# A change to a kernel

A Trainium2 kernel in raw Bass. Each change is traced through the code before it is run; then its result is given, and at the end why.

## The inputs

From the reference program:

~~~python
kernel_name = 'mk_xattn_ffn_d4_seqx_r8_63d3e1'
~~~

The reference program's inputs, by name, type and shape:

~~~text
x: float32 [16, 56, 256]
ctx_512: float32 [16, 1500, 64]
L0_xattn_Wq: float32 [2048, 256]
L0_xattn_w_kc_q: float32 [16, 128, 192]
L0_xattn_w_kc_kv: float32 [16, 128, 64]
L0_xattn_W_qr: float32 [16, 192, 64]
L0_xattn_W_kr: float32 [16, 64, 64]
L0_xattn_Wo: float32 [256, 2048]
L0_ffn_gate_w: float32 [32, 256]
L0_ffn_Wg: float32 [32, 256, 96]
L0_ffn_Wu: float32 [32, 256, 96]
L0_ffn_Wd: float32 [32, 96, 256]
L0_ffn_cWg: float32 [16, 256, 128]
L0_ffn_cWu: float32 [16, 256, 128]
L0_ffn_cWd: float32 [16, 128, 256]
L1_xattn_Wq: float32 [2048, 256]
L1_xattn_w_kc_q: float32 [16, 128, 192]
L1_xattn_w_kc_kv: float32 [16, 128, 64]
L1_xattn_W_qr: float32 [16, 192, 64]
L1_xattn_W_kr: float32 [16, 64, 64]
L1_xattn_Wo: float32 [256, 2048]
L1_ffn_gate_w: float32 [256, 32]
L1_ffn_w_gate: float32 [32, 256, 96]
L1_ffn_w_up: float32 [32, 256, 96]
L1_ffn_w_down: float32 [32, 96, 256]
L2_xattn_Wq: float32 [256, 256]
L2_xattn_Wkv_expand: float32 [512, 64]
L2_xattn_Wout: float32 [256, 256]
L2_ffn_gate_w: float32 [1024, 256]
L2_ffn_up_w: float32 [1024, 256]
L2_ffn_down_w: float32 [256, 1024]
L3_xattn_Wq: float32 [2048, 256]
L3_xattn_w_kc_q: float32 [16, 128, 192]
L3_xattn_w_kc_kv: float32 [16, 128, 64]
L3_xattn_W_qr: float32 [16, 192, 64]
L3_xattn_W_kr: float32 [16, 64, 64]
L3_xattn_Wo: float32 [256, 2048]
L3_ffn_w_gate: float32 [1024, 256]
L3_ffn_w_up: float32 [1024, 256]
L3_ffn_w_down: float32 [256, 1024]
~~~

## The kernel

This version passes the check below. Parts that the changes do not touch are left out, as marked.

~~~python
from contextlib import ExitStack
import concourse.bass as bass
from concourse import mybir
F32 = mybir.dt.float32
F32R = mybir.dt.float32r
BF16 = mybir.dt.bfloat16
U32 = mybir.dt.uint32
ALU = mybir.AluOpType
ACT = mybir.ActivationFunctionType
AX = mybir.AxisListType
B, S, D = 16, 56, 256
T = B * S
NT = T // 128
H = 16
DC = 64
L = 1500
KC = 12
KP = L // KC
HN = T // 2
NB = HN // S
# ... lines 21 to 26 stand in the diff
        self.sem, self.base = sem, 0
    def at(self, n):
        return n + self.base
class Core:
    def __init__(self, nc, ctx):
        self.nc, self.ctx, self.counts = nc, ctx, {}
    def count(self, name):
        if name not in self.counts:
            self.counts[name] = Count(self.ctx.enter_context(self.nc.semaphore(name)))
        return self.counts[name]
def arrays_of(nc, ctx, tag):
    def sb(name, shape, dt=F32):
        return ctx.enter_context(nc.sbuf_tensor(f"{tag}_{name}", shape, dt))
    def ps(name, shape, dt=F32):
        return ctx.enter_context(nc.psum_tensor(f"{tag}_{name}", shape, dt))
    return sb, ps
def start(K, ins):
    nc = K.nc
    loaded = K.count("start_loaded")
    with nc.Block() as block:
        @block.sync
        def _(sp):
            sp.dma_start(K.x[:, :, :], ins["x"].rearrange("(t p) d -> p t d", p=128)).then_inc(loaded.sem, 16)
            sp.dma_start(K.ident[:, :], ins["ident"]).then_inc(loaded.sem, 16)
            sp.dma_start(K.identb[:, :], ins["identb"]).then_inc(loaded.sem, 16)
def finish(K, out):
    nc = K.nc
    stored = K.count("finish_stored")
# ... lines 55 to 59 left out
def rope_keys(K, ins):
    nc = K.nc
    tables, loaded = K.count("rk_tables"), [K.count(f"rk_loaded{u}") for u in range(2)]
    coss, sins, roped, turned, vkept, thigh = (K.count(f"rk_{n}") for n in ("coss", "sins", "roped", "turned", "vkept", "thigh"))
    tlow = K.count("rk_tlow")
    stored_v, stored_t = [K.count(f"rk_stored_v{u}") for u in range(2)], [K.count(f"rk_stored_t{u}") for u in range(2)]
    started = K.count("start_loaded")
    STEPS = B // 2
    HD = DC // 2
    with ExitStack() as ctx:
        sb, ps = arrays_of(nc, ctx, "rk")
        kn = sb("kn", [KP, 2, 2, KC * DC])
        kc, ks = sb("kc", [KP, 2, KC, 2, DC]), sb("ks", [KP, 2, KC, 2, DC])
        cos, sin = sb("cos", [KP, KC * DC]), sb("sin", [KP, KC * DC])
        vn = sb("vn", [KP, 2, 2, KC * DC])
        th, tl = sb("th", [128, 2, L], F32R), sb("tl", [128, 2, L], F32R)
        pt = ps("pt", [128, 2, 3, 512])
        nat = ins["kn"].rearrange("(i t) p n -> p i t n", t=2)
        vdram = K.v_dram.rearrange("(i t) p n -> p i t n", t=2)
# ... lines 79 to 82 left out
            return a.rearrange("p c t d -> p t c d")
        with nc.Block() as block:
            @block.sync
            def _(sp):
# ... lines 87 to 99 stand in the diff
                with eng.Fori(1, STEPS // 2) as j:
                    for u in range(2):
                        step(j * 2 + u, u, j, False)
            @block.gpsimd
# ... lines 104 to 110 stand in the diff
                        for t in range(2):
                            last = nc.gpsimd.tensor_tensor(ks[:, u, :, t, to:to + HD], chunks(kn[:, u])[:, t, :, of:of + HD],
                                                           sin[:, :].rearrange("p (c d) -> p c d", d=DC)[:, :, to:to + HD], ALU.mult)
                        last.then_inc(sins.sem, 1)
                loops(pool, step)
            @block.vector
# ... lines 117 to 123 stand in the diff
                    nc.vector.tensor_tensor(by_batch(kc[:, u]), chunks(kn[:, u]),
                                            cos[:, None, :].to_broadcast([KP, 2, KC * DC]).rearrange("p t (c d) -> p t c d", d=DC), ALU.mult).then_inc(coss.sem, 1)
                    dve.wait_ge(coss.sem, coss.at(i + 1))
                    dve.wait_ge(sins.sem, sins.at((i + 1) * 2))
# ... lines 128 to 134 stand in the diff
                        dve.wait_ge(stored_t[u].sem, stored_t[u].at(j * 32))
                    nc.vector.tensor_tensor(tl[:, u, :].rearrange("p (g n) -> p g n", g=3), pt[:, u, :, 0:4 * KP],
                                            th[:, u, :].bitcast(F32).rearrange("p (g n) -> p g n", g=3), ALU.subtract).then_inc(tlow.sem, 1)
                loops(dve, step)
            @block.tensor
            def _(pe):
                pe.wait_ge(started.sem, started.at(48))
                def step(i, u, j, fresh):
# ... lines 143 to 145 left out
                    for c in range(KC):
                        at = (c % 4) * KP
                        last = nc.tensor.transpose(pt[:, u, c // 4, at:at + KP], kc[:, u, c, :, :].rearrange("p t d -> p (t d)"), K.ident[0:KP, 0:KP])
# ... lines 149 to 151 left out
            def _(act):
                def step(i, u, j, fresh):
                    act.wait_ge(turned.sem, turned.at(i + 1))
                    if not fresh:
# ... lines 156 to 169 stand in the diff
        self.K = K
        self.stat, self.aggr, self.std, self.rstd, self.normed, self.vareps = (K.count(f"ln_{n}") for n in (
            "stat", "aggr", "std", "rstd", "normed", "vareps"))
        sb, _ = arrays_of(K.nc, ctx, f"norm{self.stat.base}")
        self.st, self.mv = sb("st", [128, NT, 6]), sb("mv", [128, NT, 2])
        self.sd, self.rs = sb("sd", [128, NT]), sb("rs", [128, NT])
    def vector(self, dve):
        nc, K = self.K.nc, self.K
# ... lines 178 to 186 left out
        nc.vector.reciprocal(self.rs[:, :], self.sd[:, :]).then_inc(rstd.sem, 1)
        dve.wait_ge(rstd.sem, rstd.at(1))
        for t in range(NT):
            nc.vector.tensor_scalar(K.xn[:, t, :], K.x[:, t, :], self.mv[:, t, 0:1], self.rs[:, t:t + 1],
                                    ALU.subtract, ALU.mult).then_inc(normed.sem, 1)
# ... lines 192 to 197 left out
def layernorm(K, plain, split, norm=True):
    nc = K.nc
    turned, copied, lowed = (K.count(f"ln_{n}") for n in ("turned", "copied", "lowed"))
    copies = plain + split
    with ExitStack() as ctx:
        sb, ps = arrays_of(nc, ctx, f"ln{turned.base}_{K.count('ln_stat').base}")
        tp = ps("tp", [128, NT, 512])
        own = Norm(K, ctx) if norm else None
        with nc.Block() as block:
# ... lines 207 to 225 left out
            def _(pe):
                for t in range(NT if copies else 0):
                    if own is not None:
                        pe.wait_ge(own.normed.sem, own.normed.at(t + 1))
# ... lines 230 to 242 left out
        last = nc.vector.tensor_tensor(K.Al[:, 2 * g + a].rearrange("p c z d -> p z c d"), have[:, a],
                                       K.Ah[:, 2 * g + a].bitcast(F32).rearrange("p c z d -> p z c d"), ALU.subtract)
    return last
FOLD_LOADS = (("wqr", "wkr"), ("kckv", "wo"), ("kcq",), ("wq",))
def fold_weights(K, layer, side):
# ... lines 248 to 250 left out
    return {name: side.enter_context(nc.sbuf_tensor(f"fold{layer}_{name}", shape, F32, side="right")) for name, shape in shapes}
def load_fold_weights(K, ins, layer, weights, sp, k):
    loaded = K.count(f"fold_loaded{layer}")
    for name in FOLD_LOADS[k]:
        dims = " ".join("abcd"[:len(weights[name].shape) - 1])
        sp.dma_start(weights[name][:].rearrange(f"p {dims} -> p ({dims})"), ins[f"{name}{layer}"]).then_inc(loaded.sem, 16)
def fold_mla(K, layer, weights, rope):
    nc = K.nc
    loaded, made, kept = K.count(f"fold_loaded{layer}"), K.count("fold_made"), K.count("fold_kept")
    high = K.count("fold_high")
    with ExitStack() as ctx:
        sb, ps = arrays_of(nc, ctx, f"fold{layer}")
        wqr, wkr, kckv, wo, kcq, wq = (weights[name] for name in ("wqr", "wkr", "kckv", "wo", "kcq", "wq"))
        F = K.F if rope else sb("F", [CQ, H, 2, DC])
        G = sb("G", [128, H, DC])
        bank = ps("bank", [128, 8, 512])
        norm = Norm(K, ctx)
        n_groups = 8 + (H if rope else 8)
        with nc.Block() as block:
            @block.tensor
            def _(pe):
                pe.wait_ge(loaded.sem, loaded.at(96))
# ... lines 273 to 347 left out
def fold_mha(K, ins):
    nc = K.nc
    HD = D // H
    loaded, made, kept = K.count("fold_loaded2"), K.count("fold_made"), K.count("fold_kept")
    high = K.count("fold_high")
    with ExitStack() as ctx:
        sb, ps = arrays_of(nc, ctx, "fold2")
        norm = Norm(K, ctx)
        wq, wk, wv, wout = sb("wq", [HD, H, D]), sb("wk", [HD, H, DC]), sb("wv", [HD, H, DC]), sb("wout", [HD, H, D])
        bank = ps("bank", [128, 8, 512])
# ... lines 358 to 398 left out
def queries(K, qT, ahead=None):
    nc = K.nc
    made, kept = K.count("q_made"), [K.count("q_kept0"), K.count("q_kept1")]
    with ExitStack() as ctx:
        sb, ps = arrays_of(nc, ctx, f"q{made.base}")
        bank = ps("bank", [128, 4, 2, 512])
        with nc.Block() as block:
# ... lines 406 to 410 left out
            def _(dve):
                for a in range(1, H // 2, 2):
                    dve.wait_ge(made.sem, made.at(a + 1))
                    nc.vector.tensor_copy(qT[:, a, :].rearrange("p (n s) -> p n s", n=2), bank[:, a % 4, :, 0:HN]).then_inc(kept[1].sem, 1)
            @block.scalar
            def _(act):
                for a in range(0, H // 2, 2):
                    act.wait_ge(made.sem, made.at(a + 1))
                    nc.scalar.copy(qT[:, a, :].rearrange("p (n s) -> p n s", n=2), bank[:, a % 4, :, 0:HN]).then_inc(kept[0].sem, 1)
# ... lines 420 to 432 left out
def rope_queries(K, ins, qT):
    nc = K.nc
    tabled, big, bigs, roped = (K.count(f"rq_{n}") for n in ("tabled", "big", "bigs", "roped"))
    made, kept = K.count("q_made"), K.count("rq_kept")
    with ExitStack() as ctx:
        sb, ps = arrays_of(nc, ctx, "rq")
# ... lines 439 to 441 left out
        bank = ps("bank", [128, 2, 2, 512])
        out = ps("out", [128, 2, 2, 512])
        with nc.Block() as block:
# ... lines 445 to 471 left out
            def _(dve):
                dve.wait_ge(tabled.sem, tabled.at(16))
                for h in range(H):
                    if h >= 2:
                        dve.wait_ge(roped.sem, roped.at(2 * (h - 1)))
                    for k, (z, t) in enumerate(((0, 0), (0, 3), (1, 1), (1, 2))):
                        dve.wait_ge(big.sem, big.at(2 * h + z + 1))
                        nc.vector.tensor_tensor(prod[:, h % 2, t, :].rearrange("p (n s) -> p n s", n=2), bank[0:CQ, z, :, 0:HN],
                                                tab[:, t, :].rearrange("p (n s) -> p n s", n=2), ALU.mult).then_inc(bigs.sem, 1)
# ... lines 481 to 489 left out
            def _(act):
                for a in range(H // 2):
                    act.wait_ge(made.sem, made.at(2 * a + 2))
                    nc.scalar.copy(qT[:, a, :].rearrange("p (n s) -> p n s", n=2), out[:, a % 2, :, 0:HN]).then_inc(kept.sem, 1)
# ... lines 494 to 498 left out
class Keys:
    def __init__(self, K, layer, side):
        self.K = K
        def sb(name, shape, dt=F32R):
            return side.enter_context(K.nc.sbuf_tensor(f"keys{layer}_{name}", shape, dt, side="right"))
        self.kr, self.kh, self.kl = (sb(n, [128, 2, L]) for n in ("kr", "kh", "kl"))
        self.v = sb("v", [KP, 2, KC, DC], F32)
        self.krld, self.kld, self.vld = ([K.count(f"at_{n}{u}") for u in range(2)] for n in ("krld", "kld", "vld"))
    def half(self, sp, part, rows, b, u, landed):
        for z in range(2):
            sp.dma_start(part[64 * z:64 * z + 64, u, :].bitcast(F32), rows[bass.ds(b, 1), :, :].rearrange("i p n -> p (i n)")).then_inc(landed.sem, 16)
    def load_rounded(self, sp, b, u):
        self.half(sp, self.kr, self.K.th_dram, b, u, self.krld[u])
    def load_keys(self, sp, b, u):
        self.half(sp, self.kh, self.K.th_dram, b, u, self.kld[u])
        self.half(sp, self.kl, self.K.tl_dram, b, u, self.kld[u])
    def load_values(self, sp, b, u):
        sp.dma_start(self.v[:, u, :, :].rearrange("p c d -> p (c d)"),
                     self.K.v_dram[bass.ds(b, 1), :, :].rearrange("i p n -> p (i n)")).then_inc(self.vld[u].sem, 16)
    def load_first(self, sp):
        self.load_rounded(sp, 0, 0)
        self.load_keys(sp, 0, 0)
        self.load_values(sp, 0, 0)
        self.load_rounded(sp, 1, 1)
        self.load_keys(sp, 1, 1)
# ... lines 524 to 554 stand in the diff
            with eng.Fori(1, B // 2 - 1) as j:
                for u in range(2):
                    step(j * 2 + u, u, j)
            for u in range(2):
                step(B - 2 + u, u, B // 2 - 1)
        def early(b, n):
            return isinstance(b, int) and b < n
        def late(b, n):
            return isinstance(b, int) and b >= n
        def of_batch(a, b):
            return a[:, :, bass.ds(b * S, S)]
        def by_head(a):
            return a.rearrange("p (a s) -> p a s", s=S)
        with nc.Block() as block:
            @block.sync
            def _(sp):
                def step(b, u, j):
                    if not early(b, 1) and not late(b, B - 1):
                        sp.wait_ge(scored.sem, scored.at(b * KC))
                        keys.load_keys(sp, b + 1, 1 - u)
                    if not late(b, B - 2):
                        sp.wait_ge(maxed.sem, maxed.at((b + 1) * MP))
                        keys.load_rounded(sp, b + 2, u)
                    if not early(b, 1) and not late(b, B - 1):
                        sp.wait_ge(valued.sem, valued.at(b * KC))
                        keys.load_values(sp, b + 1, 1 - u)
                if not loaded_first:
                    keys.load_first(sp)
# ... lines 583 to 591 stand in the diff
                low(0, 0)
                def step(b, u, j):
                    for i in range(PAIRS):
                        slot = 2 * ((u + i // 2) % 2) + i % 2
                        pool.wait_ge(exped.sem, exped.at(b * KC + 2 * i + 2))
                        if i % 2 == 0 and not (early(b, 1) and i // 2 < 2):
# ... lines 598 to 604 stand in the diff
                            nc.gpsimd.tensor_tensor(pp[:, slot - 1, :, :], pp[:, slot - 1, :, :], pp[:, slot, :, :], ALU.add).then_inc(quaded.sem, 1)
                loops(pool, step)
            @block.tensor
            def _(pe):
# ... lines 609 to 647 stand in the diff
                        pe.wait_ge(vld[u].sem, vld[u].at((j + 1) * 16))
                        if not early(b, 1):
                            pe.wait_ge(kept.sem, kept.at(b))
                    pe.wait_ge(exped.sem, exped.at(b * KC + c + 1))
                    for z in range(2):
                        last = nc.tensor.matmul(cx[64 * z:64 * z + 64, 0, 0:W], v[:, u, c, :], p[:, c % SLOTS, z, :], start=c == 0, stop=c == KC - 1)
                    last.then_inc(valued.sem, 1)
                def total(b, u, i):
                    pe.wait_ge(quaded.sem, quaded.at(b * QUADS + i + 1))
                    for z in range(2):
# ... lines 658 to 709 stand in the diff
                        if not (early(b, 1) and c < SLOTS):
                            act.wait_ge(valued.sem, valued.at(b * KC + c - SLOTS + 1))
# ... lines 712 to 725 stand in the diff
                    nc.vector.tensor_reduce(mx3[:, u, at:at + 1], pm[0:PW, m % 2, 0:MW], AX.X, ALU.max).then_inc(maxread.sem, 1)
                def combine(b, u):
# ... lines 728 to 775 stand in the diff
        kld[u].base += B // 2 * 64
        vld[u].base += B // 2 * 16
def project(K, ahead=None):
    nc = K.nc
    made, added = K.count("pr_made"), K.count("pr_added")
    with ExitStack() as ctx:
        sb, ps = arrays_of(nc, ctx, f"pr{made.base}")
        bank = ps("bank", [128, 4, 512])
# ... lines 784 to 804 left out
def attend_causal(K, ins, qT):
    nc = K.nc
    consts, padded, qcopied, vcopied, scored, masked, topped, shifted, exped, summed, recip, normed, turned, kept, valued, stored = (
        K.count(f"ca_{n}") for n in ("consts", "padded", "qcopied", "vcopied", "scored", "masked", "topped", "shifted", "exped", "summed",
                                     "recip", "normed", "turned", "kept", "valued", "stored"))
    latld = K.count("ca_latld")
    NA, PW, W = H // 4, 2 * S, H // 2 * S
    HALVES = (0, 64)
    with ExitStack() as ctx:
        sb, ps = arrays_of(nc, ctx, "ca")
# ... lines 815 to 820 left out
        sc = ps("sc", [128, 2, 2, 512])
# ... lines 822 to 825 left out
        def by_head(a):
            return a.rearrange("p (a s) -> p a s", s=S)
        with nc.Block() as block:
            @block.sync
            def _(sp):
# ... lines 831 to 834 left out
                for at in HALVES:
                    sp.dma_start(lat[at:at + S, :, at:at + DC], ins["lat"].rearrange("b s d -> s b d")).then_inc(latld.sem, 16)
            @block.gpsimd
            def _(pool):
# ... lines 839 to 843 left out
                def queries_of(b, u):
                    if not is_first(b, 2):
                        pool.wait_ge(scored.sem, scored.at(b - 1))
                    nc.gpsimd.tensor_copy(by_head(q[:, u, :]), qT[:, :, bass.ds(b * S, S)]).then_inc(qcopied.sem, 1)
                    nc.gpsimd.tensor_copy(k[:, u, None, :], latT[:, bass.ds(b, 1), :]).then_inc(qcopied.sem, 1)
                def values_of(b, u):
                    if not is_first(b, 2):
                        pool.wait_ge(valued.sem, valued.at(b - 1))
                    nc.gpsimd.tensor_copy(v[:, u, None, :], lat[:, bass.ds(b, 1), :]).then_inc(vcopied.sem, 1)
# ... lines 853 to 866 left out
            def _(pe):
                pe.wait_ge(padded.sem, padded.at(2))
                def score(b, u):
                    pe.wait_ge(qcopied.sem, qcopied.at(2 * b + 2))
                    if not is_first(b, 2):
                        pe.wait_ge(masked.sem, masked.at(b - 1))
                    for a in range(NA):
                        for z, at in enumerate(HALVES):
                            last = nc.tensor.matmul(sc[0:PW, u, z, a * S:(a + 1) * S], q[at:at + DC, u, a * PW:(a + 1) * PW], k[at:at + DC, u, :],
                                                    start=True, stop=True)
                    last.then_inc(scored.sem, 1)
# ... lines 878 to 884 left out
                def value(b, u):
                    pe.wait_ge(kept.sem, kept.at(b + 1))
                    pe.wait_ge(vcopied.sem, vcopied.at(b + 1))
                    if not is_first(b, 2):
                        pe.wait_ge(stored.sem, stored.at(b - 1))
                    nc.tensor.matmul(cx[:, u, 0:W], v[:, u, :], pT[:, u, :], start=True, stop=True).then_inc(valued.sem, 1)
# ... lines 891 to 911 left out
            def _(dve):
                dve.wait_ge(consts.sem, consts.at(48))
                def front(b, u):
# ... lines 915 to 918 left out
                    rows = sm[:, u, :, :, :].rearrange("p z a s -> p (z a) s")
# ... lines 920 to 968 left out
def route(K, ins, layer, top_k, cw, cws, capacity, ahead=None):
    nc = K.nc
    loaded, scored, shifted, exped = (K.count(f"ro_{n}") for n in ("loaded", "scored", "shifted", "exped"))
    chain, counted = K.count("ro_chain"), K.count("ro_counted")
    W = NT * E
    links = [0]
    with ExitStack() as ctx:
        sb, ps = arrays_of(nc, ctx, f"ro{layer}")
        gw = sb("gw", [128, 2, E])
        names = "sh ex sig score gt eq pre keep sel wsel"
        sh, ex, sig, score, gt, eq, pre, keep, sel, wsel = (sb(n, [128, NT, E]) for n in names.split())
# ... lines 980 to 982 left out
        before = sb("before", [128, 2, 128])
# ... lines 984 to 992 left out
                sp.dma_start(before[:, :, :], ins["before"]).then_inc(loaded.sem, 16)
# ... lines 994 to 1076 left out
        sb, ps = arrays_of(nc, ctx, f"cr{turned.base}")
# ... lines 1078 to 1096 left out
def experts(K, tag, n_experts, width, w_gate, w_up, w_down, cw_rows, ahead=None, beside=None):
# ... lines 1098 to 1104 left out
    G = n_experts // NGR
# ... lines 1106 to 1111 left out
    spread = cw_rows.rearrange("(n e) t -> n e t", e=G)
    parts = [(k, e, max(e * width - k * 128, 0), min((e + 1) * width - k * 128, 128)) for k in range(TG) for e in range(G)
             if e * width < (k + 1) * 128 and (e + 1) * width > k * 128]
    with ExitStack() as ctx:
        sb, ps = arrays_of(nc, ctx, f"ex{tag}")
# ... lines 1117 to 1125 left out
        def halves(a):
# ... lines 1127 to 1137 left out
        def early(m, n):
            return isinstance(m, int) and m < n
# ... lines 1140 to 1296 left out
class Fp8Weights:
    W, PARTS, STEPS = 2048, 24, 9
    def __init__(self, K, side):
        nc = self.nc = K.nc
        self.loaded, self.chain = K.count("fw_loaded"), K.count("fw_chain")
        def sb(name, shape):
            return side.enter_context(nc.sbuf_tensor(f"fw_{name}", shape, F32, side="right"))
        self.part = 3 * self.W // self.PARTS
# ... lines 1305 to 1310 left out
    def quantise(self, dve, m):
# ... lines 1312 to 1317 left out
        part = self.q[:, :, :].rearrange("p k n -> p (k n)")[:, bass.ds(m * self.part, self.part)]
# ... lines 1319 to 1322 left out
    turned, kept = K.count("fw_turned"), [K.count(f"fw_kept{u}") for u in range(2)]
    with ExitStack() as ctx:
        sb, ps = arrays_of(nc, ctx, "fw")
        bank = ps("bank", [128, 8, 512])
# ... lines 1327 to 1357 left out
    I = 1024
# ... lines 1359 to 1362 left out
        sb, ps = arrays_of(nc, ctx, "ff")
# ... lines 1364 to 1469 left out
def load_ternary_weights(K, ins, sp):
    loaded = K.count("tw_loaded")
# ... lines 1472 to 1474 left out
def ffn_ternary_weights(K, ins, gT, uT, dT, ws):
    nc = K.nc
    loaded, chain, rowed, total, ready, turned, kept = (K.count(f"tw_{n}") for n in (
        "loaded", "chain", "rowed", "total", "ready", "turned", "kept"))
    links = [0]
    W = 2048
    with ExitStack() as ctx:
        sb, ps = arrays_of(nc, ctx, "tw")
        w, q = K.ternary_weights, sb("q", [128, 3, W], BF16)
        sums, rws = sb("sums", [128, 3]), sb("rws", [128, 3])
        ones = sb("ones", [128, 128])
        tot = ps("tot", [128, 512])
        bank = ps("bank", [128, 4, 1024], BF16)
# ... lines 1488 to 1531 left out
def ffn_ternary(K, gT, uT, dT, ws):
    nc = K.nc
    I = 1024
# ... lines 1535 to 1538 left out
    with ExitStack() as ctx:
        sb, ps = arrays_of(nc, ctx, "ft")
        xm, xs, xr = sb("xm", [128, NT]), sb("xs", [128, NT]), sb("xr", [128, NT])
        gs, us = sb("gs", [128, NT]), sb("us", [128, NT])
        hm, hs, hr, ds = sb("hm", [128, NT]), sb("hs", [128, NT]), sb("hr", [128, NT]), sb("ds", [128, NT])
# ... lines 1544 to 1648 left out
def mega_kernel(nc, ins, out, stages=None):
    with ExitStack() as ctx:
        K = Core(nc, ctx)
        K.x = ctx.enter_context(nc.sbuf_tensor("x_stream", [128, NT, D], F32))
        K.xn = ctx.enter_context(nc.sbuf_tensor("x_normed", [128, NT, D], F32))
        K.xnT = ctx.enter_context(nc.sbuf_tensor("x_normed_turned", [128, 2, T], F32))
        K.ident = ctx.enter_context(nc.sbuf_tensor("identity", [128, 128], F32))
        K.identb = ctx.enter_context(nc.sbuf_tensor("identity_bf16", [128, 128], BF16))
        K.th_dram = nc.dram_tensor("keys_turned_high", [B, DC, L], F32, kind="Internal").ap()
        K.tl_dram = nc.dram_tensor("keys_turned_low", [B, DC, L], F32, kind="Internal").ap()
        K.v_dram = nc.dram_tensor("keys_roped", [B, KP, KC * DC], F32, kind="Internal").ap()
        K.cw_rows = [nc.dram_tensor(f"choice_{n}", [e, T], F32, kind="Internal").ap() for n, e in enumerate((E, E // 2, E))]
        start(K, ins)
        todo = 8 if stages is None else stages
        K.fold = ExitStack()
        K.fold_weights = fold_weights(K, 0, K.fold)
        rope_keys(K, ins)
        def attention(layer):
            with ExitStack() as own:
                def sb(name, shape):
                    return own.enter_context(nc.sbuf_tensor(f"{name}_{layer}", shape, F32))
                K.Bt = sb("Bt", [128, H // 2, D])
                with ExitStack() as early:
                    qT = early.enter_context(nc.sbuf_tensor(f"qT_{layer}", [128, H // 2, T], F32))
                    with ExitStack() as folded:
                        def fsb(name, shape, dt=F32R):
                            return folded.enter_context(nc.sbuf_tensor(f"{name}_{layer}", shape, dt))
# ... lines 1676 to 1708 left out
        def feed_forward(layer):
# ... lines 1710 to 1715 left out
            with ExitStack() as own:
                def sb(name, shape, dt=F32):
                    return own.enter_context(nc.sbuf_tensor(f"{name}_f{layer}", shape, dt))
# ... lines 1719 to 1748 left out
def kernel(_stages=None, **inputs):
# ... lines 1750 to 1804 left out
    ins = {n: nc.dram_tensor(f"in_{n}", t.shape, _mybir.dt.from_np(t.dtype), kind="ExternalInput").ap() for n, t in put.items()}
# ... lines 1806 to 1809 left out
~~~

## The check

Each version is built for the chip and then run in the instruction-level simulator with its race detector on. The run must end, and the outputs must be finite and agree with the reference within bounds. A version can fail by a data race, a semaphore race, a deadlock, NaN or inf, wrong values, a read of memory that it has not written, or a refusal by the build. The simulator fills memory that was never written with NaN and refuses most reads of bytes that still belong to an earlier tile. The race detector takes semaphore waits and drains, with what follows from them, as order. Queue order serves between TensorE's matmuls and transposes, except in the row-tile case below; on another engine it does not order a compute instruction's write after an earlier compute instruction's read, whatever the distance. It also counts as data races, when nothing orders them, two engines on one PSUM bank and 32-partition quadrant, reads included; two matmuls from different row tiles of one tiling mode into one bank and quadrant; and two Pool instructions in which different Q7 cores both read or both write the same 16 partitions, the cores being counted from each operand's start partition. A wait on an engine's compute instruction covers its earlier compute instructions. Most reads of SBUF or PSUM bytes last written under another tensor's name are refused, padding included.

## Change 1, to the kernel above

~~~diff
--- before.py
+++ after.py
@@ -21,6 +21,7 @@
 CQ = 96
 E = 32
 EPS = 1e-5
+SPLIT = (slice(0, 112), slice(112, KP))
 assert HN <= 512 and KP * KC == L and NT * 128 == T
 class Count:
     def __init__(self, sem):
@@ -87,13 +88,15 @@
                 for n, a in (("cos_n", cos), ("sin_n", sin)):
                     sp.dma_start(a[:, :], ins[n]).then_inc(tables.sem, 16)
                 for u in range(2):
-                    sp.dma_start(kn[:, u, None, :, :], nat[:, u:u + 1, :, :]).then_inc(loaded[u].sem, 16)
+                    for rows in SPLIT:
+                        sp.dma_start(kn[rows, u, None, :, :], nat[rows, u:u + 1, :, :]).then_inc(loaded[u].sem, 16)
                 for k in range(4):
                     load_fold_weights(K, ins, 0, K.fold_weights, sp, k)
                 with sp.Fori(1, STEPS // 2) as j:
                     for u in range(2):
                         sp.wait_ge(roped.sem, roped.at(j * 2 + u - 1))
-                        sp.dma_start(kn[:, u, None, :, :], nat[:, bass.ds(j * 2 + u, 1), :, :]).then_inc(loaded[u].sem, 16)
+                        for rows in SPLIT:
+                            sp.dma_start(kn[rows, u, None, :, :], nat[rows, bass.ds(j * 2 + u, 1), :, :]).then_inc(loaded[u].sem, 16)
             def loops(eng, step):
                 for u in range(2):
                     step(u, u, 0, True)
@@ -104,7 +107,7 @@
             def _(pool):
                 pool.wait_ge(tables.sem, tables.at(32))
                 def step(i, u, j, fresh):
-                    pool.wait_ge(loaded[u].sem, loaded[u].at((j + 1) * 16))
+                    pool.wait_ge(loaded[u].sem, loaded[u].at((j + 1) * 32))
                     if not fresh:
                         pool.wait_ge(roped.sem, roped.at(i - 1))
                     for to, of in ((0, HD), (HD, 0)):
@@ -117,7 +120,7 @@
             def _(dve):
                 dve.wait_ge(tables.sem, tables.at(32))
                 def step(i, u, j, fresh):
-                    dve.wait_ge(loaded[u].sem, loaded[u].at((j + 1) * 16))
+                    dve.wait_ge(loaded[u].sem, loaded[u].at((j + 1) * 32))
                     if not fresh:
                         dve.wait_ge(turned.sem, turned.at(i - 1))
                         dve.wait_ge(vkept.sem, vkept.at(i - 1))
@@ -128,7 +131,7 @@
                     nc.vector.tensor_tensor(kc[:, u], kc[:, u], ks[:, u], ALU.add).then_inc(roped.sem, 1)
                     dve.wait_ge(roped.sem, roped.at(i + 1))
                     if not fresh:
-                        dve.wait_ge(stored_v[u].sem, stored_v[u].at(j * 16))
+                        dve.wait_ge(stored_v[u].sem, stored_v[u].at(j * 32))
                     nc.vector.tensor_copy(chunks(vn[:, u]), by_batch(kc[:, u])).then_inc(vkept.sem, 1)
                     dve.wait_ge(thigh.sem, thigh.at(i + 1))
                     if not fresh:
@@ -156,14 +159,15 @@
                         act.wait_ge(stored_t[u].sem, stored_t[u].at(j * 32))
                     nc.scalar.copy(th[:, u, :].rearrange("p (g n) -> p g n", g=3), pt[:, u, :, 0:4 * KP]).then_inc(thigh.sem, 1)
                     act.wait_ge(vkept.sem, vkept.at(i + 1))
-                    act.dma_start(vdram[:, bass.ds(i, 1), :, :], vn[:, u, None, :, :]).then_inc(stored_v[u].sem, 16)
+                    for rows in SPLIT:
+                        act.dma_start(vdram[rows, bass.ds(i, 1), :, :], vn[rows, u, None, :, :]).then_inc(stored_v[u].sem, 16)
                     act.wait_ge(thigh.sem, thigh.at(i + 1))
                     act.dma_start(hdram[:, bass.ds(i, 1), :], th[:, u, None, :].bitcast(F32)).then_inc(stored_t[u].sem, 16)
                     act.wait_ge(tlow.sem, tlow.at(i + 1))
                     act.dma_start(ldram[:, bass.ds(i, 1), :], tl[:, u, None, :].bitcast(F32)).then_inc(stored_t[u].sem, 16)
                 loops(act, step)
                 for u in range(2):
-                    act.wait_ge(stored_v[u].sem, stored_v[u].at(STEPS // 2 * 16))
+                    act.wait_ge(stored_v[u].sem, stored_v[u].at(STEPS // 2 * 32))
                     act.wait_ge(stored_t[u].sem, stored_t[u].at(STEPS // 2 * 32))
 class Norm:
     def __init__(self, K, ctx):
@@ -524,31 +528,35 @@
         self.load_values(sp, 1, 1)
 def attend(K, layer, qT, keys, loaded_first):
     nc = K.nc
-    names = ("const", "qhigh", "qlow", "scored", "exped", "valued", "paired", "quaded", "dened", "kept", "freed", "maxed", "maxread",
+    names = ("const", "qround", "qhigh", "qlow", "scored", "exped", "valued", "paired", "quaded", "dened", "kept", "freed", "maxed", "maxread",
              "maxcomb", "rowed", "shifts", "recip")
-    (const, qhigh, qlow, scored, exped, valued, paired, quaded, dened, kept, freed, maxed, maxread, maxcomb, rowed, shifts, recip) = (
+    (const, qround, qhigh, qlow, scored, exped, valued, paired, quaded, dened, kept, freed, maxed, maxread, maxcomb, rowed, shifts, recip) = (
         K.count(f"at_{n}") for n in names)
+    cleared = K.count("at_cleared")
     kr, kh, kl, v, krld, kld, vld = keys.kr, keys.kh, keys.kl, keys.v, keys.krld, keys.kld, keys.vld
     W = H // 2 * S
     NP, PW = 4, 2 * S
     NM, MW = 3, L // 3
     MP = 2 * NP * NM
     PAIRS, SLOTS, QUADS = KC // 2, 6, KC // 4
+    LAG = 2
     AHEAD = 4
-    PARTS = 4
+    PARTS = (slice(0, 3 * S), slice(3 * S, 6 * S), slice(6 * S, W))
     assert W <= 512 and NP * PW == W and AHEAD + 4 * (PAIRS - 1) == MP
     with ExitStack() as ctx:
         sb, ps = arrays_of(nc, ctx, f"at{layer}")
-        qh, ql = sb("qh", [128, 2, W], F32R), sb("ql", [128, 2, W], F32R)
+        qr, qh, ql = sb("qr", [128, 2, W], F32R), sb("qh", [128, 2, W], F32R), sb("ql", [128, 2, W], F32R)
         p = sb("p", [KP, SLOTS, 2, W])
         pp = sb("pp", [KP, 4, 2, W])
         mx3, mx = sb("mx3", [PW, 2, MP]), sb("mx", [PW, 2, 2 * NP])
         shift, pick = sb("shift", [128, 2, W], F32R), sb("pick", [128, KP], F32R)
+        own = sb("own", [64 + NP, NP])
         ones = sb("ones", [KP, DC])
         cs, rden = sb("cs", [128, 2, 2, W]), sb("rden", [128, W])
         sc = ps("sc", [128, 2, 2, 512])
         cx = ps("cx", [128, 2, 512])
         pm = ps("pm", [128, 2, 512])
+        row = sc[0:64 + NP, 1, :, W:W + S]
         def loops(eng, step):
             for u in range(2):
                 step(u, u, 0)
@@ -583,9 +591,14 @@
                 loops(sp, step)
             @block.gpsimd
             def _(pool):
-                for n, (part, value) in enumerate(((shift[:, :, :], 0.0), (pick[:, :], 0.0), (pick[0:1, :], 1.0), (pick[64:65, :], 1.0), (ones[:, :].bitcast(F32R), 1.0))):
+                for n, (part, value) in enumerate(((shift[:, :, :], 0.0), (pick[:, :], 0.0), (pick[0:NP, :], 1.0), (pick[64:64 + NP, :], 1.0),
+                                                   (ones[:, :].bitcast(F32R), 1.0), (own[:, :].bitcast(F32R), 0.0))):
                     nc.gpsimd.memset(part.bitcast(F32), value).then_inc(const.sem, 1)
                     pool.wait_ge(const.sem, const.at(n + 1))
+                for z in range(2):
+                    rows = slice(64 * z, 64 * z + NP)
+                    nc.gpsimd.tensor_copy(own[rows, :], K.ident[rows, 64 * z:64 * z + NP]).then_inc(const.sem, 1)
+                    pool.wait_ge(const.sem, const.at(7 + z))
                 def low(b, u):
                     nc.gpsimd.tensor_tensor(by_head(ql[:, u, :]), of_batch(qT, b), by_head(qh[:, u, :].bitcast(F32)), ALU.subtract).then_inc(qlow.sem, 1)
                 pool.wait_ge(qhigh.sem, qhigh.at(1))
@@ -598,7 +611,7 @@
                             pool.wait_ge(dened.sem, dened.at(b * QUADS + i // 2 - 1))
                         nc.gpsimd.tensor_tensor(pp[:, slot, :, :], p[:, 2 * i % SLOTS, :, :], p[:, (2 * i + 1) % SLOTS, :, :],
                                                 ALU.add).then_inc(paired.sem, 1)
-                        if i == 0 and not late(b, B - 1):
+                        if i == 1 and not late(b, B - 1):
                             low(b + 1, 1 - u)
                         if i % 2:
                             pool.wait_ge(paired.sem, paired.at(b * PAIRS + i + 1))
@@ -609,39 +622,40 @@
                 def piece(b, u, j, m):
                     if m == 0:
                         pe.wait_ge(krld[u].sem, krld[u].at((j + 1) * 32))
-                        pe.wait_ge(qhigh.sem, qhigh.at(b + 1))
-                        if not early(b, 1):
-                            pe.wait_ge(shifts.sem, shifts.at(b * 2))
-                    if m >= 2:
+                        pe.wait_ge(qround.sem, qround.at(b + 1))
+                    if not (early(b, 1) and m < 2):
                         pe.wait_ge(maxread.sem, maxread.at(b * MP + m - 1))
                     z, a, n = m % 2, m // 2 // NM, m // 2 % NM
                     half = slice(64 * z, 64 * z + 64)
-                    nc.tensor.matmul(pm[0:PW, m % 2, 0:MW], qh[half, u, a * PW:(a + 1) * PW], kr[half, u, n * MW:(n + 1) * MW],
+                    nc.tensor.matmul(pm[0:PW, m % 2, 0:MW], qr[half, u, a * PW:(a + 1) * PW], kr[half, u, n * MW:(n + 1) * MW],
                                      start=True, stop=True).then_inc(maxed.sem, 1)
                 def rows(b, u):
+                    if not early(b, 1):
+                        pe.wait_ge(exped.sem, exped.at(b * KC))
                     pe.wait_ge(maxcomb.sem, maxcomb.at(b + 1))
                     for z in range(2):
-                        for a in range(NP):
-                            last = nc.tensor.matmul(pm[64 * z:64 * z + 1, z, a * PW:(a + 1) * PW], mx[:, u, z * NP + a:z * NP + a + 1],
-                                                    K.ident[0:PW, 0:PW], start=True, stop=True)
+                        for n in range(2):
+                            last = nc.tensor.matmul(sc[64 * z:64 * z + NP, 1, n, W:W + S], mx[:, u, z * NP:(z + 1) * NP],
+                                                    K.ident[0:PW, n * S:(n + 1) * S], start=True, stop=True)
                     last.then_inc(rowed.sem, 1)
                 def score(b, u, j, c):
                     if c == 0:
                         pe.wait_ge(kld[u].sem, kld[u].at((j + 1) * 64))
                         pe.wait_ge(qlow.sem, qlow.at(b + 1))
-                        pe.wait_ge(shifts.sem, shifts.at((b + 1) * 2))
                     if not (early(b, 1) and c < 2):
                         pe.wait_ge(exped.sem, exped.at(b * KC + c - 1))
                     halves = (slice(0, 64), slice(64, 128))
                     part = slice(c * KP, (c + 1) * KP)
                     for z, half in enumerate(halves):
-                        nc.tensor.matmul(sc[0:KP, c % 2, z, 0:W], pick[half, :], shift[half, u, :], start=True, stop=False)
-                    for z, half in enumerate(halves):
-                        nc.tensor.matmul(sc[0:KP, c % 2, z, 0:W], kh[half, u, part], qh[half, u, :], start=False, stop=False)
+                        nc.tensor.matmul(sc[0:KP, c % 2, z, 0:W], kh[half, u, part], qh[half, u, :], start=True, stop=False)
                     for z, half in enumerate(halves):
                         nc.tensor.matmul(sc[0:KP, c % 2, z, 0:W], kh[half, u, part], ql[half, u, :], start=False, stop=False)
                     for z, half in enumerate(halves):
-                        last = nc.tensor.matmul(sc[0:KP, c % 2, z, 0:W], kl[half, u, part], qh[half, u, :], start=False, stop=True)
+                        nc.tensor.matmul(sc[0:KP, c % 2, z, 0:W], kl[half, u, part], qh[half, u, :], start=False, stop=False)
+                    if c == 0:
+                        pe.wait_ge(shifts.sem, shifts.at(b + 1))
+                    for z, half in enumerate(halves):
+                        last = nc.tensor.matmul(sc[0:KP, c % 2, z, 0:W], pick[half, :], shift[half, u, :], start=False, stop=True)
                     last.then_inc(scored.sem, 1)
                 def value(b, u, j, c):
                     if c == 0:
@@ -658,52 +672,57 @@
                         last = nc.tensor.matmul(cx[64 * z:64 * z + 64, 1, 0:W], ones[:, :], pp[:, 2 * ((u + i) % 2), z, :],
                                                 start=i == 0, stop=i == QUADS - 1)
                     last.then_inc(dened.sem, 1)
+                def values(b, u, j, i):
+                    for y in range(2):
+                        value(b, u, j, 2 * i + y)
                 for m in range(MP):
                     piece(0, 0, 0, m)
+                pe.wait_ge(cleared.sem, cleared.at(1))
                 rows(0, 0)
-                pe.wait_ge(const.sem, const.at(5))
+                pe.wait_ge(const.sem, const.at(8))
                 for m in range(AHEAD):
                     piece(1, 1, 0, m)
-                score(0, 0, 0, 0)
-                score(0, 0, 0, 1)
                 def step(b, u, j):
-                    if not early(b, 1):
-                        total(b - 1, 1 - u, QUADS - 1)
-                    for i in range(PAIRS - 1):
+                    for i in range(PAIRS):
+                        def pieces(slot):
+                            if slot < 2 * (PAIRS - 1) and not late(b, B - 1):
+                                for m in range(2):
+                                    piece(b + 1, 1 - u, j + u, AHEAD + 2 * slot + m)
+                            if slot >= 2 * (PAIRS - 1) and not late(b, B - 2):
+                                for m in range(2):
+                                    piece(b + 2, u, j + 1, 2 * slot + m - 4 * (PAIRS - 1))
+                        pieces(2 * i)
                         for y in range(2):
-                            if not late(b, B - 1):
-                                for m in range(2):
-                                    piece(b + 1, 1 - u, j + u, AHEAD + 4 * i + 2 * y + m)
-                            score(b, u, j, 2 * i + 2 + y)
-                        for y in range(2):
-                            value(b, u, j, 2 * i + y)
-                        if i == 3:
+                            score(b, u, j, 2 * i + y)
+                        pieces(2 * i + 1)
+                        if i >= LAG:
+                            values(b, u, j, i - LAG)
+                        elif not early(b, 1):
+                            values(b - 1, 1 - u, j + u - 1, i - LAG + PAIRS)
+                            total(b - 1, 1 - u, i + 1)
+                        if i == PAIRS - LAG:
                             total(b, u, 0)
-                    if not late(b, B - 1):
-                        rows(b + 1, 1 - u)
-                    total(b, u, 1)
-                    for y in range(2):
-                        value(b, u, j, KC - 2 + y)
-                    if not late(b, B - 2):
-                        for m in range(AHEAD):
-                            piece(b + 2, u, j + 1, m)
-                    if not late(b, B - 1):
-                        for y in range(2):
-                            score(b + 1, 1 - u, j + u, y)
-                    else:
-                        total(b, u, QUADS - 1)
+                        if i == PAIRS - 1 and not late(b, B - 1):
+                            rows(b + 1, 1 - u)
                 loops(pe, step)
+                for i in range(LAG):
+                    values(B - 1, 1, B // 2 - 1, PAIRS - LAG + i)
+                    total(B - 1, 1, i + 1)
             @block.scalar
             def _(act):
+                def rounded(b, u):
+                    nc.scalar.copy(by_head(qr[:, u, :]), of_batch(qT, b)).then_inc(qround.sem, 1)
                 def high(b, u):
                     nc.scalar.copy(by_head(qh[:, u, :]), of_batch(qT, b)).then_inc(qhigh.sem, 1)
                 def keep(b, u):
+                    act.wait_ge(valued.sem, valued.at((b + 1) * KC))
                     act.wait_ge(dened.sem, dened.at((b + 1) * QUADS))
                     if not early(b, 2):
                         act.wait_ge(freed.sem, freed.at(b - 1))
                     nc.scalar.copy(cs[:, u, :, :], cx[:, :, 0:W]).then_inc(kept.sem, 1)
+                rounded(0, 0)
+                rounded(1, 1)
                 high(0, 0)
-                high(1, 1)
                 def step(b, u, j):
                     for c in range(KC):
                         act.wait_ge(scored.sem, scored.at(b * KC + c + 1))
@@ -712,14 +731,17 @@
                             lag_b, lag_c = (b, c - SLOTS) if c >= SLOTS else (b - 1, c - SLOTS + KC)
                             act.wait_ge(paired.sem, paired.at(lag_b * PAIRS + lag_c // 2 + 1))
                         nc.scalar.activation(p[:, c % SLOTS, :, :], sc[0:KP, c % 2, :, 0:W], ACT.Exp).then_inc(exped.sem, 1)
-                        if c == 1 and not early(b, 1):
+                        if c == 1 and not late(b, B - 1):
+                            high(b + 1, 1 - u)
+                        if c == 3 and not early(b, 1):
                             keep(b - 1, 1 - u)
-                    if not late(b, B - 2):
-                        high(b + 2, u)
+                        if c == 5 and not late(b, B - 2):
+                            rounded(b + 2, u)
                 loops(act, step)
                 keep(B - 1, 1)
             @block.vector
             def _(dve):
+                nc.vector.memset(row, 0.0).then_inc(cleared.sem, 1)
                 def maximum(b, u, m):
                     dve.wait_ge(maxed.sem, maxed.at(b * MP + m + 1))
                     at = m % 2 * (NP * NM) + m // 2
@@ -728,48 +750,53 @@
                     dve.wait_ge(maxread.sem, maxread.at((b + 1) * MP))
                     nc.vector.tensor_reduce(mx[:, u, :], mx3[:, u, :].rearrange("p (a m) -> p a m", m=NM), AX.X, ALU.max,
                                             negate=True).then_inc(maxcomb.sem, 1)
+                def spread(b, u):
                     if early(b, 1):
-                        dve.wait_ge(const.sem, const.at(5))
+                        dve.wait_ge(const.sem, const.at(8))
                     dve.wait_ge(rowed.sem, rowed.at(b + 1))
-                    for z in range(2):
-                        nc.vector.tensor_copy(shift[64 * z:64 * z + 1, u, :], pm[64 * z:64 * z + 1, z, 0:W]).then_inc(shifts.sem, 1)
+                    shape = [64 + NP, NP, 2, S]
+                    nc.vector.tensor_tensor(shift[0:64 + NP, u, :].rearrange("p (a i s) -> p a i s", a=NP, i=2),
+                                            row[:, None, :, :].to_broadcast(shape), own[:, :, None, None].to_broadcast(shape),
+                                            ALU.mult).then_inc(shifts.sem, 1)
                 def invert(b, u, n):
                     if n == 0:
                         dve.wait_ge(kept.sem, kept.at(b + 1))
                         if not early(b, 1):
                             dve.wait_ge(freed.sem, freed.at(b))
-                    part = slice(n * PW, (n + 1) * PW)
-                    nc.vector.reciprocal(rden[:, part], cs[:, u, 1, part]).then_inc(recip.sem, 1)
+                    nc.vector.reciprocal(rden[:, PARTS[n]], cs[:, u, 1, PARTS[n]]).then_inc(recip.sem, 1)
                 def normalize(b, u):
-                    dve.wait_ge(recip.sem, recip.at((b + 1) * PARTS))
+                    dve.wait_ge(recip.sem, recip.at((b + 1) * len(PARTS)))
                     nc.vector.tensor_tensor(of_batch(K.cT, b), by_head(cs[:, u, 0, :]), by_head(rden[:, :]), ALU.mult).then_inc(freed.sem, 1)
                 for m in range(MP):
                     maximum(0, 0, m)
                 combine(0, 0)
+                spread(0, 0)
                 for m in range(AHEAD):
                     maximum(1, 1, m)
                 def step(b, u, j):
-                    for i in range(PAIRS - 1):
-                        if not late(b, B - 1):
+                    for i in range(PAIRS):
+                        if i < PAIRS - 1 and not late(b, B - 1):
                             for m in range(4):
                                 maximum(b + 1, 1 - u, AHEAD + 4 * i + m)
-                        if not early(b, 1):
-                            if i < PARTS:
-                                invert(b - 1, 1 - u, i)
-                            else:
-                                normalize(b - 1, 1 - u)
-                    if not late(b, B - 1):
-                        combine(b + 1, 1 - u)
-                    if not late(b, B - 2):
-                        for m in range(AHEAD):
-                            maximum(b + 2, u, m)
+                        if i == 0 and not early(b, 2):
+                            normalize(b - 2, u)
+                        if i >= LAG and i < LAG + len(PARTS) and not early(b, 1):
+                            invert(b - 1, 1 - u, i - LAG)
+                        if i == PAIRS - 2 and not late(b, B - 1):
+                            combine(b + 1, 1 - u)
+                        if i == PAIRS - 1 and not late(b, B - 2):
+                            for m in range(AHEAD):
+                                maximum(b + 2, u, m)
+                        if i == PAIRS - 1 and not late(b, B - 1):
+                            spread(b + 1, 1 - u)
                 loops(dve, step)
-                for n in range(PARTS):
+                normalize(B - 2, 0)
+                for n in range(len(PARTS)):
                     invert(B - 1, 1, n)
                 normalize(B - 1, 1)
-    for c, n in ((const, 5), (qhigh, B), (qlow, B), (scored, B * KC), (exped, B * KC), (valued, B * KC), (paired, B * PAIRS), (quaded, B * QUADS),
-                 (dened, B * QUADS), (kept, B), (freed, B), (maxed, B * MP), (maxread, B * MP), (maxcomb, B), (rowed, B), (shifts, 2 * B),
-                 (recip, PARTS * B)):
+    for c, n in ((const, 8), (cleared, 1), (qround, B), (qhigh, B), (qlow, B), (scored, B * KC), (exped, B * KC), (valued, B * KC), (paired, B * PAIRS),
+                 (quaded, B * QUADS), (dened, B * QUADS), (kept, B), (freed, B), (maxed, B * MP), (maxread, B * MP), (maxcomb, B), (rowed, B),
+                 (shifts, B), (recip, len(PARTS) * B)):
         c.base += n
     for u in range(2):
         krld[u].base += B // 2 * 32
~~~

### Trace

1. Hunks in order.
 - `SPLIT` is new: rows 0:112 and 112:125.
 - `rope_keys`: each `kn` load and `vn` store becomes two DMAs. The `loaded[u]` and `stored_v[u]` waits go from 16 to 32 per trip.
 - `attend` names: new counts `qround` and `cleared`; `LAG = 2`; three unequal `PARTS`; new SBUF `qr` and `own`; `row` is `sc[0:68, 1, :, 448:504]`.
 - Pool: wider `pick` ones, `own` built, `low` moved to `i == 1`.
 - PE: pieces read `qr`, rows go to `sc`, the shift matmul comes last, values trail by two pairs.
 - ACT: `rounded`, `high` and `keep` are placed at c = 5, 1 and 3.
 - DVE: row memset, `spread`, later `normalize`.
 - The base table is updated.

2. Do the split DMAs count correctly? `loaded[u]` gets 2 x 16 = 32 per trip. Both readers wait for `(j + 1) * 32`: 32 at j=0, 128 at j=3. The next load into slot u waits on `roped`, which follows both readers' waits, so two trips never share the count. `stored_v[u]` is awaited at `j * 32` before `vn` is rewritten and at 128 at the end. The rows 112:125 keep the partition in dim 0. Closed.

3. Does `row` hold only written bytes? W + S = 504, within 512. DVE's `memset(row, 0.0)` covers partitions 0..67 in both slot-1 banks. PE waits `cleared.at(1)` before `rows(0, 0)`. Matmuls then write partitions 0..3 and 64..67; scores write columns 0:448 only. `start=True` clears bits, not data, as the Trainium skill's PSUM page states, so the zeros on 4..63 stay.

4. Values of the shift: `row[64z+a, n, s]` equals `mx[n*56+s, z*4+a]`. `own` is the identity on rows 0..3 and 64..67 and zero between. The product places head pair a in columns a*112 + i*56 + s, and `pick` sums four rows, of which one is nonzero per column. Rows 68..127 of `shift` are zero from the Pool memset. The result is the same shift as before, added last. The tensor_tensor has one PSUM input and three free dims, and starts at partition 0 everywhere. Legal.

5. Pool setup: six memsets give `const` 1..6, each waited. The copies wait 7 and 8. The copy at partition 64 uses a differently counted Q7 core than the `own` memset, but `const.at(6)` stands between. PE and DVE wait for 8, and the base adds 8.

6. Can PE rows meet the last exp in slot 1? `rows(b + 1)` first waits `exped.at((b + 1) * KC)`, so exp c=11 has read. DVE's spread then reads both slot-1 banks; meanwhile PE may write slot 0 only, since `shifts.at(b + 2)` is awaited inside score(b+1, 0), before score(b+1, 1). The first batch follows the same order. Row tiles: rows has K=112 for both z; score half z stays in bank z. No conflict.

7. `pm`: piece m=0 of batch b waits `maxread.at(b*24 - 1)`, which is m=22 of the previous batch, the last user of bank 0. m=1 waits b*24, m=23's read. With slots 0..9 giving m=4..23 and slots 10, 11 giving m=0..3 of b+2, the order of counts holds.

8. `qr[u]` rewritten by `rounded(b + 2, u)` after c=5 of b: ACT has waited scored b*12+6, and PE issued all pieces of b before score(b, 0). `high(b + 1)` overwrites `qh` of b-1, whose scores are done and whose `low` was awaited by PE through `qlow`. Does `low(b + 1)` lack a qhigh wait? At i=1 Pool has waited `exped` b*12+4, which is exp c=3, behind `high` at c=1. Covered.

9. `cx`: `keep(b - 1)` waits valued b*12 and dened b*3. PE reaches both at i=1 of step b. value(b, 0) at i=2 waits `kept.at(b)`, and total(b, 0) at i=4 follows it. `keep` waits `freed.at(b - 1)` for its own b; normalize(b-2) comes at i=0 of step b, so `cs` is free.

10. Is there a cycle? Middle step b:
 - exp 2 needs value c=8 of b-1, issued at i=0.
 - exp 4 follows keep, which needs i=1 of PE.
 - exp 6 needs value 0 at i=2, while score 6 needs only exp 4.
 - exp 11 needs value 5 at i=4; rows comes at i=5.
 - Pool pair 2 needs dened b*3, total(b-1, 2) at i=1. Pool pair 4 needs b*3+1, total(b, 0) at i=4, which needs only pairs 0 and 1.
 - DVE at i=2 waits kept after supplying m=12..15. At i=5 it handles m=0..3 of b+2 before spread, and PE issues those before rows.
 No cycle.

11. Start and end: at the start, DVE's spread(0) waits rowed 1 and const 8, PE's rows needs cleared and maxcomb, and Pool's constants need nothing. At the end, step 15 takes values of 14, then the tail does pairs 4, 5 of 15 and totals 1, 2. `keep(15)` needs freed 14, normalize(13) at step 15; the tail then does normalize 14, invert 15 and normalize 15. freed ends at 16 and recip at 48 = 3 x 16. shifts totals 16, matching its base.

12. Same-engine DVE hazards: writing `mx3[u]` for b+2 after combine(b) read it is ordered by PE's `maxcomb` wait in rows(b) and the later pieces. `mx` is ordered by `rowed`. `rden` is ordered by `freed.at(b)` at n == 0, and the unequal parts 168, 168, 112 cover 448.

13. Loads: `load_values(b + 1)` waits valued b*12, now reached at i=1 of step b, well before its use at i=2 of the next step. `vld` for batch b-1 is read at c=0 in its own step, so its j is right. `load_rounded` and `load_keys` keep valid thresholds.

14. Space: `qr` adds 3584 bytes and `own` 16 bytes per partition. The total cannot be formed, since other allocations are left out. PSUM is unchanged at eight banks.

15. Weighed: the riskiest new access is the DVE read of `row` in slot-1 score banks. It is closed by the `exped.at(b * KC)` wait before rows and `shifts.at(b + 1)` inside score c=0. No fault is found; the remaining doubt is unseen space and builder limits. The forecast is that the check is passed.

Verdict before the run: it passes the check (chance of passing: 83 in 100).

### Result

The version passed the check. It also gave the right result on a Trainium2 chip.

## Why change 1 passed

A near version failed with a data race:

~~~text
PsumBankConflict: PSUM bank conflict (core 0): Activation READ(at0_sc) and the earlier PE WRITE(at0_sc) both use PSUM bank 2, partitions 0-31, and nothing orders them: the earlier instruction is PE instruction #805 and engine Activation is only synchronized with PE instructions through #802.
Prior Instruction I-2024 :  PE Matmult wait:S[at_maxcomb]>=2 out=[dt.float32@at0_sc_set+1472:[[2048, 4], [1, 56]]] in=[dt.float32@identity_set:[[128, 112], [1, 56]], dt.float32@at0_mx_set+8:[[16, 112], [1, 4]]] start_tensor_calc=True stop_tensor_calc=True tile_size=(128, 32) tile_position=(0, 0) 
[cut]
~~~

From that version to this one (the hunks that bear on the fault; 3 others are left out):

~~~diff
--- before.py
+++ after.py
@@ -631,4 +631,6 @@
                                      start=True, stop=True).then_inc(maxed.sem, 1)
                 def rows(b, u):
+                    if not early(b, 1):
+                        pe.wait_ge(exped.sem, exped.at(b * KC))
                     pe.wait_ge(maxcomb.sem, maxcomb.at(b + 1))
                     for z in range(2):
@@ -693,6 +696,4 @@
                             score(b, u, j, 2 * i + y)
                         pieces(2 * i + 1)
-                        if i == PAIRS - 1 and not late(b, B - 1):
-                            rows(b + 1, 1 - u)
                         if i >= LAG:
                             values(b, u, j, i - LAG)
@@ -702,4 +703,6 @@
                         if i == PAIRS - LAG:
                             total(b, u, 0)
+                        if i == PAIRS - 1 and not late(b, B - 1):
+                            rows(b + 1, 1 - u)
                 loops(pe, step)
                 for i in range(LAG):
~~~

The riskiest place is `row = sc[0:64 + NP, 1, :, W:W + S]`. It shares both slot-1 score banks with the last exponential of the previous batch. Different columns do not help: the check's rule forbids two engines on one PSUM bank and 32-partition quadrant unless something orders them.

In this version `rows` starts, for every batch after the first, with `pe.wait_ge(exped.sem, exped.at(b * KC))`. Batch 1 therefore waits for count 12, which is the exponential of c = 11 in batch 0. DVE's `spread` reads the same banks only after `rowed`, so it too comes after that exponential.

The near version lacked this wait. Its message names a PE write with `S[at_maxcomb]>=2` at `at0_sc_set+1472`. Since 1472 = 1024 + 448, this is slot 1, n = 0, column W, in `rows(1, 1)`. `maxcomb` orders PE after DVE's maxima and says nothing about ACT. The Activation read is likely the c = 11 exponential of batch 0. It waits for its own score, while the write was issued later.

Moving `rows` behind `values` and `total` does not cover it alone: `values` at i = 5 waits only through c = 7.

The trace in hindsight. The forecast was right. Step 6 decided it: "`rows(b + 1)` first waits `exped.at((b + 1) * KC)`", and step 15 named the same bank and the same wait. The pass settles the doubt left open in steps 14 and 15: space, whose total needed allocations left out of the print, and builder limits. It also bears out step 10's finding of no cycle. For this version the chip's right result is a separate run; the near version's conflict on a chip is not run.

To carry over. When a small result is placed in spare columns of a PSUM bank that another engine still reads, check for a wait on that reader before the write, because the conflict is counted by bank and 32-partition quadrant, whatever the columns.
